# Edge-phase constants held in PSUM: the column ramp and message bias move to bank 5, and the layernorm nodes' PSUM work narrows to bank 4

A Trainium2 kernel in raw Bass, reviewed for correctness before it was run.

## The reference

~~~python
import numpy as np
import jax
import jax.numpy as jnp
def _softmax(x, axis=-1):
    return jax.nn.softmax(x, axis=axis)
def _gelu(x):
    return jax.nn.gelu(x, approximate=True)
def _silu(x):
    return jax.nn.silu(x)
def _sigmoid(x):
    return jax.nn.sigmoid(x)
def _layernorm(x, axis=-1, eps=1e-05):
    m = jnp.mean(x, axis=axis, keepdims=True)
    v = jnp.var(x, axis=axis, keepdims=True)
    return (x - m) / jnp.sqrt(v + eps)
def _scatter_add(tgt, idx, src, axis=0):
    return tgt.at[idx].add(src)
def _segment_sum(src, seg, n):
    return jax.ops.segment_sum(src, seg, n)
kernel_name = 'mk_gnn_resnorm_d2_gnn_r8_b2e21c'
def setup_inputs(seed: int=0):
    np.random.seed(seed)
    _w = jnp.asarray
    def _rec_inputs():
        import jax
        import jax.numpy as jnp
        _gk = jax.random.key(seed)
        x = -0.000202 + 1 * jax.random.normal(jax.random.fold_in(_gk, 1), (12500, 128), jnp.float32)
        _s = jax.random.randint(jax.random.fold_in(_gk, 2), (100000,), 0, 12500, jnp.int32)
        _d = jax.random.randint(jax.random.fold_in(_gk, 3), (100000,), 0, 12500, jnp.int32)
        _loop = jnp.arange(12500, dtype=jnp.int32)
        src = jnp.concatenate([_s, _d, _loop])
        dst = jnp.concatenate([_d, _s, _loop])
        _o = jnp.argsort(dst, stable=True)
        src = src[_o]
        dst = dst[_o]
        edge_type_8 = jax.random.randint(jax.random.fold_in(_gk, 13), (212500,), 0, 8, jnp.int32)
        edge_weight = jax.random.uniform(jax.random.fold_in(_gk, 14), (212500,), jnp.float32, 0.0, 1)
        return (x, src, dst, edge_type_8, edge_weight)
    x, src, dst, edge_type_8, edge_weight = _rec_inputs()
    def _L0_gnn_setup():
        import jax, jax.numpy as jnp
        import numpy as np
        N_NODES = 6250
        N_EDGES = 75000
        D_IN = 128
        D_OUT = 128
        key = jax.random.key(seed)
        k = jax.random.split(key, 6)
        node_feats = jax.random.normal(k[0], (N_NODES, D_IN), dtype=jnp.float32)
        edge_feats = jax.random.uniform(k[1], (N_EDGES,), dtype=jnp.float32)
        src = jax.random.randint(k[2], (N_EDGES,), 0, N_NODES, dtype=jnp.int32)
        dst = jax.random.randint(k[3], (N_EDGES,), 0, N_NODES, dtype=jnp.int32)
        W_msg = jax.random.normal(k[4], (D_IN, D_IN), dtype=jnp.float32) * (1.0 / np.sqrt(D_IN))
        b_msg = jnp.zeros((D_IN,), dtype=jnp.float32)
        W_out = jax.random.normal(k[5], (D_IN, D_OUT), dtype=jnp.float32) * (1.0 / np.sqrt(D_IN))
        b_out = jnp.zeros((D_OUT,), dtype=jnp.float32)
        return {'node_feats': node_feats, 'edge_feats': edge_feats, 'src': src, 'dst': dst, 'W_msg': W_msg, 'b_msg': b_msg, 'W_out': W_out, 'b_out': b_out}
    _L0_gnn_all = _L0_gnn_setup()
    _L0_gnn_in = {k: v for k, v in _L0_gnn_all.items() if k in ('W_msg', 'b_msg', 'W_out', 'b_out')}
    del _L0_gnn_all
    def _L1_gnn_setup():
        import jax, jax.numpy as jnp
        import numpy as np
        N_ENT = 12500
        def _rgcn_layer(x, W, SW, b, src, dst, rel):
            xt = jnp.einsum('nd,rde->rne', x, W)
            msg = xt[rel, src]
            agg = jax.ops.segment_sum(msg, dst, num_segments=x.shape[0])
            return jax.nn.relu(agg + x @ SW + b)
        key = jax.random.key(seed)
        ks = jax.random.split(key, 8)
        d, R, E = (128, 8, 75000)
        scale = 1.0 / np.sqrt(d)
        return {'entity_emb': jax.random.normal(ks[0], (N_ENT, d), dtype=jnp.float32), 'w1': jax.random.normal(ks[1], (R, d, d), dtype=jnp.float32) * scale, 'sl1': jax.random.normal(ks[2], (d, d), dtype=jnp.float32) * scale, 'b1': jnp.zeros((d,), dtype=jnp.float32), 'w2': jax.random.normal(ks[3], (R, d, d), dtype=jnp.float32) * scale, 'sl2': jax.random.normal(ks[4], (d, d), dtype=jnp.float32) * scale, 'b2': jnp.zeros((d,), dtype=jnp.float32), 'edge_index': jax.random.randint(ks[5], (2, E), 0, N_ENT, dtype=jnp.int64), 'edge_type': jax.random.randint(ks[6], (E,), 0, R, dtype=jnp.int64)}
    _L1_gnn_all = _L1_gnn_setup()
    _L1_gnn_in = {k: v for k, v in _L1_gnn_all.items() if k in ('w1', 'sl1', 'b1', 'w2', 'sl2', 'b2')}
    del _L1_gnn_all
    return {'x': x, 'src': src, 'dst': dst, 'edge_type_8': edge_type_8, 'edge_weight': edge_weight, 'L0_gnn_W_msg': _L0_gnn_in['W_msg'], 'L0_gnn_b_msg': _L0_gnn_in['b_msg'], 'L0_gnn_W_out': _L0_gnn_in['W_out'], 'L0_gnn_b_out': _L0_gnn_in['b_out'], 'L1_gnn_w1': _L1_gnn_in['w1'], 'L1_gnn_sl1': _L1_gnn_in['sl1'], 'L1_gnn_b1': _L1_gnn_in['b1'], 'L1_gnn_w2': _L1_gnn_in['w2'], 'L1_gnn_sl2': _L1_gnn_in['sl2'], 'L1_gnn_b2': _L1_gnn_in['b2']}
def reference(x, src, dst, edge_type_8, edge_weight, L0_gnn_W_msg, L0_gnn_b_msg, L0_gnn_W_out, L0_gnn_b_out, L1_gnn_w1, L1_gnn_sl1, L1_gnn_b1, L1_gnn_w2, L1_gnn_sl2, L1_gnn_b2):
    import jax
    import jax.numpy as jnp
    def _L0_gnn_ref(node_feats, edge_feats, src, dst, W_msg, b_msg, W_out, b_out):
        import jax, jax.numpy as jnp
        import numpy as np
        N_NODES = 6250
        N_EDGES = 75000
        D_IN = 128
        D_OUT = 128
        edge_in = node_feats[src] * edge_feats[:, None]
        msg = jax.nn.relu(edge_in @ W_msg + b_msg)
        agg = jax.ops.segment_sum(msg, dst, num_segments=node_feats.shape[0])
        return jax.nn.relu(agg @ W_out + b_out)
    def _L1_gnn_ref(entity_emb, w1, sl1, b1, w2, sl2, b2, edge_index, edge_type):
        import jax, jax.numpy as jnp
        import numpy as np
        N_ENT = 12500
        def _rgcn_layer(x, W, SW, b, src, dst, rel):
            xt = jnp.einsum('nd,rde->rne', x, W)
            msg = xt[rel, src]
            agg = jax.ops.segment_sum(msg, dst, num_segments=x.shape[0])
            return jax.nn.relu(agg + x @ SW + b)
        src, dst = (edge_index[0], edge_index[1])
        x = _rgcn_layer(entity_emb, w1, sl1, b1, src, dst, edge_type)
        x = _rgcn_layer(x, w2, sl2, b2, src, dst, edge_type)
        return x
    edge_index = jnp.stack([src, dst])
    x = _layernorm(x + _L0_gnn_ref(x, edge_weight, src, dst, L0_gnn_W_msg, L0_gnn_b_msg, L0_gnn_W_out, L0_gnn_b_out), axis=-1)
    x = _layernorm(x + _L1_gnn_ref(x, L1_gnn_w1, L1_gnn_sl1, L1_gnn_b1, L1_gnn_w2, L1_gnn_sl2, L1_gnn_b2, edge_index, edge_type_8), axis=-1)
    return x
_drawn_inputs = setup_inputs
def setup_inputs(seed=0):
    import zlib
    import numpy as np
    out = dict(_drawn_inputs(seed))
    spreads = {'L0_gnn_b_msg': (0.0, 0.1),
     'L0_gnn_b_out': (0.0, 0.1),
     'L1_gnn_b1': (0.0, 0.493),
     'L1_gnn_b2': (0.0, 0.8)}
    factors = {}
    for name, (base, spread) in spreads.items():
        noise = np.random.default_rng([zlib.crc32(name.encode()), seed]).standard_normal(out[name].shape)
        drawn = base * np.exp(spread * noise) if base else spread * noise
        out[name] = jnp.asarray(drawn.astype(out[name].dtype))
    for name, factor in factors.items():
        out[name] = (out[name] * factor).astype(out[name].dtype)
    return out
~~~

## The kernel before

This version passed the check below.

Parts that the change does not touch are left out, as marked.

~~~python
from contextlib import ExitStack
import concourse.bass as bass
from concourse import mybir
P = 128
F32 = mybir.dt.float32
I32 = mybir.dt.int32
ALU = mybir.AluOpType
ACT = mybir.ActivationFunctionType
AX = mybir.AxisListType.X
UNROLL = 4
TPG = 8
HALF = TPG // 2
GROUP = TPG * P
ROWS = 104
NO_NODE = float(1 << 20)
LN_EPS = 1e-5
class Block:
    def __init__(self, b, first, u):
        self.b = b
        self.n = b + first
        self.u = u % UNROLL
class At:
# ... lines 23 to 50 left out
def build(nc, x, src, dst, edge_type, edge_weight, W_msg, b_msg, W_out, b_out,
          w1, sl1, b1, w2, sl2, b2, out):
    N, D = x.shape
    E = src.shape[0]
    R = w1.shape[0]
    assert D == P
    BLOCKS = -(-N // P)
    NP = BLOCKS * P
    TAIL = N - (BLOCKS - 1) * P
    GROUPS = -(-(-(-E // GROUP)) // UNROLL) * UNROLL
    EXTRA = -(-BLOCKS // UNROLL) * UNROLL
    SLOTS = -(-(GROUPS + EXTRA) // ROWS) * ROWS
    CHUNKS = SLOTS // ROWS
    assert GROUPS == 2 * ROWS and UNROLL % 2 == 0
    LAG = -(-(GROUPS // 2 * P - N) // P) + 1
    RD = R * D
    H = RD // 2
    ctx = ExitStack()
    with ctx:
        def sb(name, shape, dt=F32):
            return ctx.enter_context(nc.sbuf_tensor(name, shape, dt))
        def sem(name):
            return ctx.enter_context(nc.semaphore(name))
        def ring_sems(name, n):
            return [sem(f"{name}{i}") for i in range(n)]
        msg_table = nc.dram_tensor("msg_table", (N, D), F32, kind="Internal").ap()
        rel_tables = [nc.dram_tensor(f"rel_table{i}", (NP * R, D), F32, kind="Internal").ap()
                      for i in range(2)]
        x1_dram = nc.dram_tensor("x1_dram", (NP, D), F32, kind="Internal").ap()
        agg = sb("agg", [P, NP + P])
        msg_index = sb("msg_index", [P, SLOTS, TPG], I32)
        rel_index = sb("rel_index", [P, SLOTS, TPG], I32)
        place = sb("place", [P, SLOTS, TPG])
        weight = sb("weight", [P, SLOTS, TPG])
        base_row = sb("base_row", [1, SLOTS], I32)
        unfit_sb = sb("unfit_sb", [1, 1], I32)
        ident = sb("ident", [P, P])
        columns = sb("columns", [P, P])
        ones = sb("ones", [P, P])
        eps = sb("eps", [P, 1])
        wm = sb("wm", [P, D])
        wo = sb("wo", [P, D])
        bo = sb("bo", [1, D])
        bm = sb("bm", [P, D])
        wr = [sb(f"wr{i}", [P, RD]) for i in range(2)]
        ws = [sb(f"ws{i}", [P, D]) for i in range(2)]
        br = [sb(f"br{i}", [P, 1]) for i in range(2)]
        index = sb("index", [P, UNROLL, TPG], I32)
        rows = sb("rows", [P, UNROLL, TPG, D])
        onehot = sb("onehot", [P, 2, TPG, P])
        xin = sb("xin", [P, UNROLL, D])
        sums = sb("sums", [P, 2, P])
        y = sb("y", [P, 2, D])
        stats = sb("stats", [P, 2, 6])
# ... lines 105 to 109 left out
        tab = sb("tab", [P, UNROLL, RD])
        raws = [[sb(f"raw{c}_{a}", [P, GROUP], F32 if a == "weight" else I32)
                 for a in ("src", "dst", "type", "weight")] for c in range(2)]
        raw = raws[0]
        flt = [sb(f"flt_{a}", [P, GROUP]) for a in ("src", "rel", "place")]
        low = sb("low", [ROWS, CHUNKS])
        beyond = sb("beyond", [ROWS, 2])
        least = sb("least", [ROWS, 2])
        early = sb("early", [ROWS, 2])
        before = sb("before", [P, P])
        quads = rows[0:ROWS, :, :, :].rearrange("p u t (n f) -> p (u t n) f", f=4)
        sorted_dram = nc.dram_tensor("sorted_edges", (SLOTS * GROUP, 4), F32,
                                     kind="Internal").ap()
        member = sb("member", [P, BLOCKS])
        fill = sb("fill", [P, BLOCKS])
        fill_int = sb("fill_int", [P, BLOCKS], I32)
        rank = sb("rank", [P, BLOCKS])
        slot = sb("slot", [P, 1], I32)
        slot_f = sb("slot_f", [P, 1])
        quad = sb("quad", [P, 4])
        bank = [ctx.enter_context(nc.psum_tensor(f"bank{i}", [P, 512], F32)) for i in range(8)]
        ps_tab = [bank[0], bank[1]]
        ps_edge = [bank[2], bank[3]]
        ps_a = [bank[4], bank[5]]
        ps_t = [bank[6], bank[7]]
        s_const = sem("s_const")
        s_w = sem("s_w")
        s_raw = [ring_sems(f"s_raw{c}", 4) for c in range(2)]
        class LayoutSems:
            def __init__(self, name):
                self.clear = sem(f"{name}_clear")
                self.dve = sem(f"{name}_dve")
                self.flt = sem(f"{name}_flt")
                self.tr = sem(f"{name}_tr")
                self.te = sem(f"{name}_te")
                self.low = sem(f"{name}_low")
                self.cnt = sem(f"{name}_cnt")
                self.flag = sem(f"{name}_flag")
        lay, lay2 = LayoutSems("lay"), LayoutSems("lay2")
        s_quads = sem("s_quads")
        s_part = sem("s_part")
        s_partuse = sem("s_partuse")
        s_blank = sem("s_blank")
        s_blanked = sem("s_blanked")
        s_link = sem("s_link")
        s_member = sem("s_member")
        s_ranked = sem("s_ranked")
        s_quad = sem("s_quad")
        s_dealt = sem("s_dealt")
        s_start = sem("s_start")
        class NodeSems:
            def __init__(self, name, ln=False, table=False):
                if ln or not table or name == "msg":
                    self.xin = ring_sems(f"{name}_xin", UNROLL)
                    self.xuse = sem(f"{name}_xuse")
                if ln:
                    self.sums = sem(f"{name}_sums")
                    self.a = sem(f"{name}_a")
                    self.bn = sem(f"{name}_bn")
                    self.mv = sem(f"{name}_mv")
                    self.std = sem(f"{name}_std")
                    self.rstd = sem(f"{name}_rstd")
                    self.norm = sem(f"{name}_norm")
                    self.nst = ring_sems(f"{name}_nst", UNROLL)
                if table:
                    self.t = sem(f"{name}_t")
                    self.feat = sem(f"{name}_feat")
                    self.prod = sem(f"{name}_prod")
                    self.tabd = sem(f"{name}_tabd")
                    self.taba = sem(f"{name}_taba")
                    self.agg = sem(f"{name}_agg")
                    self.tst = ring_sems(f"{name}_tst", UNROLL)
        msg_sems = NodeSems("msg", table=True)
        node_sems = [NodeSems("n0", ln=True, table=True), NodeSems("n1", table=True),
                     NodeSems("n2", ln=True)]
        s_cut = sem("s_cut")
        s_pool_turn = sem("s_pool_turn")
        s_dve_turn = sem("s_dve_turn")
        s_zero = sem("s_zero")
        class EdgeSems:
            def __init__(self, name):
                self.index = sem(f"{name}_index")
                self.rows = [ring_sems(f"{name}_rows{k}", 2) for k in range(UNROLL)]
                self.hot = sem(f"{name}_hot")
                self.scaled = sem(f"{name}_scaled")
                self.relu = sem(f"{name}_relu")
                self.prod = sem(f"{name}_prod")
                self.added = sem(f"{name}_added")
        edge_main, edge_extra = EdgeSems("e"), EdgeSems("x")
        block = ctx.enter_context(nc.Block())
        IN_ORDER = 2
        LOADS = [1, 3]
        BATCHES = 8
        def load_edges(eng, c):
            if c:
                eng.wait_ge(lay.clear, 1)
            for k, a in enumerate((src, dst, edge_type, edge_weight)):
                left = min(E - c * ROWS * GROUP, ROWS * GROUP)
                full, part = divmod(left, GROUP)
                at, done = c * ROWS * GROUP, 0
                for m in ([full] if full == ROWS else [full // 16 * 16, full % 16]):
                    eng.dma_start(raws[c][k][done:done + m, :],
                                  a[at:at + m * GROUP].rearrange("(p n) -> p n", p=m)
# ... lines 213 to 223 left out
        def dve_layout(sems, chunks, sorted_edges):
            link = [0]
            def linked(ins):
                ins.then_inc(sems.dve, 1)
                link[0] += 1
                nc.vector.wait_ge(sems.dve, link[0])
            if not sorted_edges:
                for k, empty in enumerate((0, int(NO_NODE), 0, 0)):
                    ins = nc.vector.memset(raws[1][k][96:ROWS, :], empty)
                ins.then_inc(sems.clear, 1)
            f_src, f_rel, f_place = (a[0:ROWS, :] for a in flt)
            for c in range(chunks):
# ... lines 236 to 249 left out
                if not sorted_edges:
                    linked(nc.vector.tensor_scalar(f_src, f_place, float(P), None, ALU.is_ge))
                    linked(nc.vector.tensor_reduce(out=beyond[:, c:c + 1], in_=f_src, axis=AX,
                                                   op=ALU.add))
                    linked(nc.vector.tensor_tensor(out=early[:, c:c + 1], in0=low[:, c:c + 1],
                                                   in1=least[:, c:c + 1], op=ALU.is_lt))
                nc.vector.tensor_copy(f_src, e_src)
                nc.vector.scalar_tensor_tensor(out=f_rel, in0=e_src, scalar=float(R), in1=e_type,
                                               op0=ALU.mult, op1=ALU.add).then_inc(sems.flt, 1)
            nc.vector.wait_ge(sems.low, 1)
            ins = nc.vector.tensor_copy(base_row[0:1, 0:chunks * ROWS],
                                        bank[0][0:1, 0:chunks * ROWS])
            if not sorted_edges:
                nc.vector.wait_ge(sems.cnt, 1)
                ins = nc.vector.tensor_scalar(unfit_sb[0:1, 0:1], bank[1][0:1, 0:1],
                                              float(E - GROUPS * GROUP), None, ALU.add)
            ins.then_inc(sems.flag, 1)
        def pe_layout(sems, chunks, sorted_edges):
            batch = 0
            for c in range(chunks):
# ... lines 270 to 273 left out
                for a in (flt[0][0:ROWS, :], flt[1][0:ROWS, :], flt[2][0:ROWS, :], e_weight):
                    for h in range(2):
                        need(nc.tensor, sems.te, batch - 7)
                        for j in range(HALF):
                            t = h * HALF + j
                            ins = nc.tensor.transpose(bank[batch % 8][:, j * ROWS:(j + 1) * ROWS],
                                                      a[:, t * P:(t + 1) * P],
                                                      ident[0:ROWS, 0:ROWS])
                        ins.then_inc(sems.tr, 1)
                        batch += 1
            need(nc.tensor, sems.te, batch)
            for c in range(chunks):
                ins = nc.tensor.matmul(bank[0][0:1, c * ROWS:(c + 1) * ROWS], low[:, c:c + 1],
                                       ident[0:ROWS, 0:ROWS], start=True, stop=True)
            ins.then_inc(sems.low, 1)
            if not sorted_edges:
                faults = [a[:, c:c + 1] for a in (beyond, early) for c in range(chunks)]
                for i, a in enumerate(faults):
                    ins = nc.tensor.matmul(bank[1][0:1, 0:1], a, ones[0:ROWS, 0:1], start=i == 0,
                                           stop=i == len(faults) - 1)
                ins.then_inc(sems.cnt, 1)
            nc.tensor.wait_ge(sems.flag, 1)
        def act_layout(sems, chunks):
            batch = 0
            for c in range(chunks):
                for a in (msg_index, rel_index, place, weight):
                    for h in range(2):
                        nc.scalar.wait_ge(sems.tr, batch + 1)
                        nc.scalar.activation(
                            a[:, c * ROWS:(c + 1) * ROWS, h * HALF:(h + 1) * HALF],
                            bank[batch % 8][:, 0:HALF * ROWS].rearrange("p (j g) -> p g j",
                                                                        j=HALF),
                            ACT.Copy).then_inc(sems.te, 1)
                        batch += 1
            nc.scalar.wait_ge(sems.te, batch)
        EP = max(d for d in range(1, P + 1) if E % d == 0)
        TILES = E // EP
        PARTS = -(-TILES // GROUP)
        while TILES % PARTS:
            PARTS += 1
        PT = TILES // PARTS
# ... lines 315 to 330 left out
        def dve_sort():
            v = nc.vector
            links = [0]
            def linked(ins):
                ins.then_inc(s_link, 1)
                links[0] += 1
                v.wait_ge(s_link, links[0])
# ... lines 338 to 341 left out
            for n in range(2 * PARTS):
                deal = n >= PARTS
                v.wait_ge(s_part, 4 * 16 * (n + 1))
                for k in range(3):
                    ins = v.tensor_copy(flt[k][0:EP, 0:PT], raw[k][0:EP, 0:PT])
                linked(ins)
                linked(v.tensor_scalar(raw[0][0:EP, 0:PT], raw[1][0:EP, 0:PT], P.bit_length() - 1,
                                       None, ALU.logical_shift_right))
                if n == PARTS:
                    linked(v.tensor_scalar(fill[:, :], fill[:, :], float(GROUP - 1), None,
                                           ALU.add))
                    linked(v.tensor_copy(fill_int[:, :], fill[:, :]))
                    shift = GROUP.bit_length() - 1
# ... lines 355 to 358 left out
                    v.wait_ge(s_start, 2)
                    linked(v.tensor_copy(sums[0:BLOCKS, 0, :], bank[2][0:BLOCKS, 0:P]))
                    v.sem_inc(s_start, 1)
                    v.wait_ge(s_start, 4)
                    linked(v.tensor_copy(fill[:, :], bank[3][:, 0:BLOCKS]))
                first, each = links[0], 7 if deal else 2
                with v.Fori(0, PT) as t:
                    step = [0]
                    def then(ins):
                        ins.then_inc(s_link, 1)
                        step[0] += 1
                        v.wait_ge(s_link, t * each + (first + step[0]))
                    col = bass.ds(t, 1)
                    then(v.tensor_scalar(member[0:EP, :], columns[0:EP, 0:BLOCKS],
                                         raw[0][0:EP, col], None, ALU.is_equal))
                    v.sem_inc(s_member, 1)
                    v.wait_ge(s_ranked, t + (n * PT + 1))
                    if deal:
                        then(v.tensor_tensor(out=rank[0:EP, :], in0=bank[0][0:EP, 0:BLOCKS],
                                             in1=fill[0:EP, :], op=ALU.add))
                        then(v.tensor_tensor(out=rank[0:EP, :], in0=rank[0:EP, :],
                                             in1=member[0:EP, :], op=ALU.mult))
                        then(v.tensor_reduce(out=slot_f[0:EP, :], in_=rank[0:EP, :], axis=AX,
                                             op=ALU.add))
                        then(v.tensor_copy(slot[0:EP, :], slot_f[0:EP, :]))
                        for f, a in enumerate(flt):
# ... lines 385 to 388 left out
                    then(v.tensor_tensor(out=fill[:, :], in0=fill[:, :],
                                         in1=bank[1][:, 0:BLOCKS], op=ALU.add))
                    each_is = step[0]
                assert each_is == each
                links[0] += each * PT
                v.sem_inc(s_partuse, 1)
        def pe_sort():
            p = nc.tensor
            for n in range(2 * PARTS):
                if n == PARTS:
                    p.wait_ge(s_start, 1)
                    p.transpose(bank[2][0:BLOCKS, 0:P], fill[:, :], ident[:, :]
                                ).then_inc(s_start, 1)
                    p.wait_ge(s_start, 3)
                    p.matmul(bank[3][:, 0:BLOCKS], sums[0:BLOCKS, 0, :],
                             before[0:BLOCKS, 0:BLOCKS], start=True, stop=True
                             ).then_inc(s_start, 1)
                with p.Fori(0, PT) as t:
                    p.wait_ge(s_member, t + (n * PT + 1))
                    p.matmul(bank[0][0:EP, 0:BLOCKS], before[0:EP, 0:EP], member[0:EP, :],
                             start=True, stop=True)
                    p.matmul(bank[1][:, 0:BLOCKS], ones[0:EP, :], member[0:EP, :],
                             start=True, stop=True).then_inc(s_ranked, 1)
        def pool_sort():
            g = nc.gpsimd
# ... lines 414 to 430 left out
        IDX_LEAD = 2
# ... lines 432 to 442 left out
                                 ACT.Copy).then_inc(sems.index, 1)
        def act_relu(layer, sems, st):
            if layer:
                return
            for h in range(2):
                nc.scalar.wait_ge(sems.scaled, st.n * 2 + (h + 1))
                v = rows[:, st.u, h * HALF:(h + 1) * HALF, :]
                nc.scalar.activation(v, v, ACT.Relu).then_inc(sems.relu, 1)
        def pool_gather(layer, sems, st, lead):
            table = msg_table if layer == 0 else rel_tables[layer - 1]
            nc.gpsimd.wait_ge(sems.index, st.n + 1)
            need(nc.gpsimd, sems.prod, st.n - UNROLL + 1)
            pass_waits(nc.gpsimd, s_pool_turn)
            for t in range(TPG):
                nc.gpsimd.indirect_dma_start(
                    rows[:, st.u, t, :], None, table,
                    bass.IndirectOffsetOnAxis(ap=index[:, st.u, t:t + 1], axis=0)
                ).then_inc(sems.rows[st.u][t // HALF], 16)
        def dve_group(layer, sems, st, lead):
            k = st.u % 2
            need(nc.vector, sems.prod, st.n - 1)
            nc.vector.tensor_tensor(
                out=onehot[:, k, :, :],
                in0=columns[:, :].unsqueeze(1).to_broadcast([P, TPG, P]),
                in1=group_cols(place, st, lead).rearrange("p o t -> p (o t)").unsqueeze(2)
                .to_broadcast([P, TPG, P]),
                op=ALU.is_equal).then_inc(sems.hot, 1)
            if layer == 0:
                w = group_cols(weight, st, lead)
                for h in range(2):
                    nc.vector.wait_ge(sems.rows[st.u][h], gathered(st))
                    for j in range(HALF):
                        t = h * HALF + j
                        ins = nc.vector.scalar_tensor_tensor(
                            out=rows[:, st.u, t, :], in0=rows[:, st.u, t, :],
                            scalar=w[:, 0, t:t + 1], in1=bm[:, :], op0=ALU.mult, op1=ALU.add)
                    ins.then_inc(sems.scaled, 1)
        def dve_add(sems, st, lead):
            k = st.u % 2
            base = nc.vector.value_load(base_row[0:1, at_index(st.b + lead)], min_val=0,
                                        max_val=N)
            nc.vector.wait_ge(sems.prod, st.n + 1)
            need(nc.vector, sems.added, st.n)
            window = agg[:, bass.ds(base, P)]
            nc.vector.tensor_tensor(out=window, in0=window, in1=ps_edge[k][:, 0:P],
                                    op=ALU.add).then_inc(sems.added, 1)
        def pe_group(layer, sems, st):
            k = st.u % 2
            nc.tensor.wait_ge(sems.hot, st.n + 1)
            need(nc.tensor, sems.added, st.n - 1)
            for h in range(2):
                if layer == 0:
                    nc.tensor.wait_ge(sems.relu, st.n * 2 + (h + 1))
                else:
                    nc.tensor.wait_ge(sems.rows[st.u][h], gathered(st))
                for j in range(HALF):
                    t = h * HALF + j
                    ins = nc.tensor.matmul(ps_edge[k][:, 0:P], rows[:, st.u, t, :],
                                           onehot[:, k, t, :], start=t == 0, stop=t == TPG - 1)
            ins.then_inc(sems.prod, 1)
        def edge_step(eng, layer, sems, at, per_step, groups, lead, first):
            for q in range(per_step):
# ... lines 505 to 528 left out
        QUAD = 4
        SHEET = QUAD * P
        SHEETS = -(-N // SHEET)
        CUT = (N - (SHEETS - 1) * SHEET) // QUAD
        assert N % QUAD == 0
        sheet_in = tab[:, :, 0:QUAD * D]
        sheet_out = tab[:, :, QUAD * D:2 * QUAD * D]
        sheet_feat = rows[:, 0:2, 0:QUAD, :].rearrange("p k u n -> p k (u n)")
        def parts(st):
            return CUT if isinstance(st.b, int) and st.b == SHEETS - 1 else P
        def move_sheet(eng, st, slot, dram, load, semaphores):
            r = parts(st)
# ... lines 541 to 549 left out
        def load_sheet(eng, st):
            need(eng, msg_sems.xuse, st.n - UNROLL + 1)
            move_sheet(eng, st, sheet_in, x, True, msg_sems.xin)
        def message_table(eng):
            s = msg_sems
            def emit(at):
                st = at.block(0, SHEETS)
                if eng is nc.sync and st is not None:
                    eng.wait_ge(s.tabd, st.n + 1)
                    move_sheet(eng, st, sheet_out, msg_table, False, s.tst)
                    ahead = at.block(-UNROLL, SHEETS)
                    if ahead is not None:
                        load_sheet(eng, ahead)
                if eng is nc.tensor and st is not None:
                    r = parts(st)
                    eng.wait_ge(s.xin[st.u], loaded(st))
                    if r % 16:
                        eng.wait_ge(s_cut, 16)
                    need(eng, s.feat, st.n - 1)
                    for u in range(QUAD):
                        ins = eng.transpose(ps_t[st.u % 2][:, u * P:u * P + r],
                                            sheet_in[0:r, st.u, u * D:(u + 1) * D],
                                            ident[0:r, 0:r])
                    ins.then_inc(s.xuse, 1)
                if eng is nc.scalar and st is not None:
                    eng.wait_ge(s.xuse, st.n + 1)
                    need(eng, s.prod, st.n - 1)
                    w = slice(0, parts(st))
                    to, of = (a.rearrange("p (u n) -> p u n", u=QUAD)[:, :, w]
                              for a in (sheet_feat[:, st.u % 2, :], ps_t[st.u % 2][:, :]))
                    eng.activation(to, of, ACT.Copy).then_inc(s.feat, 1)
                if eng is nc.vector and st is not None:
                    r = parts(st)
                    eng.wait_ge(s.prod, st.n + 1)
                    need(eng, s.tst[st.u], loaded(st) - 16)
                    eng.tensor_copy(sheet_out[0:r, st.u, :], ps_a[st.u % 2][0:r, :]
                                    ).then_inc(s.tabd, 1)
                st = at.block(1, SHEETS)
                if eng is nc.tensor and st is not None:
                    r = parts(st)
                    eng.wait_ge(s.feat, st.n + 1)
                    need(eng, s.tabd, st.n - 1)
                    for u in range(QUAD):
                        ins = eng.matmul(ps_a[st.u % 2][0:r, u * D:(u + 1) * D],
                                         sheet_feat[:, st.u % 2, u * P:u * P + r], wm[:, :],
                                         start=True, stop=True)
                    ins.then_inc(s.prod, 1)
            late = 1 if eng is nc.tensor else 0
            early = UNROLL if eng is nc.sync else 0
            pipeline(eng, emit, SHEETS + late, (late, SHEETS - 1 - early))
        PRODUCTS = (3, 0)
        LAST_STAGE = (4, 1, 2)
        LOAD_AHEAD = 2
        def act_nodes(layer, stage):
            sems = node_sems[layer]
            st = stage(PRODUCTS[layer] + 1) if layer < 2 else None
            if st is not None:
                k = st.u % 2
                nc.scalar.wait_ge(sems.prod, st.n + 1)
                need(nc.scalar, sems.tst[st.u], loaded(st) - 16)
                nc.scalar.activation(tab[:, st.u, H:RD], ps_tab[1][:, :], ACT.Copy
                                     ).then_inc(sems.taba, 1)
                nc.scalar.activation(agg[:, span(st)], ps_t[k][:, P:2 * P], ACT.Identity,
                                     bias=br[layer][:, :]).then_inc(sems.agg, 1)
            st = stage(0)
            if st is not None:
                k = st.u % 2
# ... lines 617 to 620 left out
                else:
                    need(nc.scalar, sems.a, st.n - 1)
                    nc.scalar.activation(sums[:, k, :], agg[:, span(st)],
                                         ACT.Copy if layer == 0 else ACT.Relu
                                         ).then_inc(sems.sums, 1)
            st = stage(3) if layer == 0 else None
            if st is not None:
                k = st.u % 2
                nc.scalar.wait_ge(sems.t, st.n + 1)
                need(nc.scalar, sems.prod, st.n - 1)
                nc.scalar.activation(feat[:, k, :], ps_t[k][:, 0:P], ACT.Copy
                                     ).then_inc(sems.feat, 1)
            st = stage(1)
            if st is not None and layer != 1:
                k = st.u % 2
                nc.scalar.wait_ge(sems.mv, st.n + 1)
                need(nc.scalar, sems.rstd, st.n - 1)
                nc.scalar.activation(std[:, k, :], mv[:, k, 1:2], ACT.Sqrt, bias=eps[:, :]
                                     ).then_inc(sems.std, 1)
        def pe_nodes(layer, stage):
            sems = node_sems[layer]
            st = stage(0) if layer != 1 else None
            if st is not None:
                k = st.u % 2
                nc.tensor.wait_ge(sems.sums, st.n + 1)
                need(nc.tensor, sems.xuse, st.n - 1)
                if layer == 0:
                    nc.tensor.matmul(ps_a[k][:, 0:D], sums[:, k, :], wo[:, :], start=True,
                                     stop=False)
                    ins = nc.tensor.matmul(ps_a[k][:, 0:D], ones[0:1, :], bo[0:1, :],
                                           start=False, stop=True)
                else:
                    ins = nc.tensor.transpose(ps_a[k][:, 0:D], sums[:, k, :], ident[:, :])
                ins.then_inc(sems.a, 1)
            st = stage(2) if layer == 0 else None
            if st is not None:
                k = st.u % 2
                nc.tensor.wait_ge(sems.norm, st.n + 1)
                need(nc.tensor, sems.feat, st.n - 1)
                need(nc.tensor, sems.agg, st.n - 1)
                nc.tensor.transpose(ps_t[k][:, 0:P], normed[:, st.u, :], ident[:, :]
                                    ).then_inc(sems.t, 1)
            st = stage(PRODUCTS[layer]) if layer < 2 else None
            if st is not None:
                k = st.u % 2
                nc.tensor.wait_ge(sems.feat, st.n + 1)
                need(nc.tensor, sems.tabd, st.n)
                need(nc.tensor, sems.agg, st.n)
                for h in range(2):
                    nc.tensor.matmul(ps_tab[h][:, :], feat[:, k, :],
                                     wr[layer][:, h * H:(h + 1) * H], start=True, stop=True)
                nc.tensor.matmul(ps_t[k][:, P:2 * P], ws[layer][:, :], feat[:, k, :],
                                 start=True, stop=True).then_inc(sems.prod, 1)
        def dve_nodes(layer, stage):
            sems = node_sems[layer]
            st = stage(PRODUCTS[layer] + 1) if layer < 2 else None
            if st is not None:
                nc.vector.wait_ge(sems.prod, st.n + 1)
                need(nc.vector, sems.tst[st.u], loaded(st) - 16)
                nc.vector.tensor_copy(tab[:, st.u, 0:H], ps_tab[0][:, :]).then_inc(sems.tabd, 1)
            st = stage(2) if layer != 1 else None
            if st is not None:
                k = st.u % 2
                nc.vector.wait_ge(sems.std, st.n + 1)
                nc.vector.reciprocal(rstd[:, k, :], std[:, k, :]).then_inc(sems.rstd, 1)
                nc.vector.wait_ge(sems.rstd, st.n + 1)
                need(nc.vector, sems.nst[st.u], loaded(st) - 16)
                if layer == 0:
                    need(nc.vector, sems.t, st.n - UNROLL + 1)
                nc.vector.tensor_scalar(normed[:, st.u, :], y[:, k, :], mv[:, k, 0:1],
                                        rstd[:, k, :], ALU.subtract, ALU.mult
                                        ).then_inc(sems.norm, 1)
            st = stage(1) if layer != 1 else None
            if st is not None:
                k = st.u % 2
                nc.vector.wait_ge(sems.xin[st.u], loaded(st))
                nc.vector.wait_ge(sems.a, st.n + 1)
                need(nc.vector, sems.norm, st.n - 1)
                nc.vector.scalar_tensor_tensor(
                    out=y[:, k, :], in0=ps_a[k][:, 0:D], scalar=0.0, in1=xin[:, st.u, :],
                    op0=ALU.max, op1=ALU.add).then_inc(sems.xuse, 1)
                nc.vector.wait_ge(sems.xuse, st.n + 1)
                nc.vector.bn_stats(stats[:, k, :], y[:, k, :]).then_inc(sems.bn, 1)
                nc.vector.wait_ge(sems.bn, st.n + 1)
                pass_waits(nc.vector, s_dve_turn)
                nc.vector.bn_aggr(mv[:, k, :], stats[:, k, :]).then_inc(sems.mv, 1)
        def sync_nodes(layer, stage):
            sems = node_sems[layer]
            st = stage(-LOAD_AHEAD) if layer != 1 else None
            if st is not None:
                r = rows_in(st) if layer == 0 else P
                need(nc.sync, sems.xuse, st.n - UNROLL + 1)
                nc.sync.dma_start(xin[0:r, st.u, :], (x if layer == 0 else x1_dram)[span(st, r), :]
                                  ).then_inc(sems.xin[st.u], 16)
            st = stage(PRODUCTS[layer] + 1) if layer < 2 else None
            if st is not None:
                nc.sync.wait_ge(sems.tabd, st.n + 1)
                nc.sync.wait_ge(sems.taba, st.n + 1)
                table = rel_tables[layer].rearrange("(n r) d -> n (r d)", r=R)
                nc.sync.dma_start(table[span(st), :], tab[:, st.u, :]).then_inc(sems.tst[st.u], 16)
            st = stage(2) if layer != 1 else None
            if st is not None:
                nc.sync.wait_ge(sems.norm, st.n + 1)
# ... lines 724 to 757 left out
        def tables_ready(eng, layer):
            if layer == 0:
                all_stored(eng, msg_sems.tst, SHEETS)
                need(eng, s_cut, 32 if CUT % 16 else 0)
            else:
# ... lines 763 to 791 left out
        weights = (
            (wm[:, :], W_msg), (wo[:, :], W_out), (bo[:, :], b_out.unsqueeze(0)),
            (bm[:, :], b_msg.partition_broadcast(P)),
            (ws[0][:, :], sl1), (ws[1][:, :], sl2),
            (br[0][:, :], b1.unsqueeze(1)), (br[1][:, :], b2.unsqueeze(1)),
            (wr[0][:, :].rearrange("p (r e) -> p r e", r=R), w1.rearrange("r d e -> d r e")),
            (wr[1][:, :].rearrange("p (r e) -> p r e", r=R), w2.rearrange("r d e -> d r e")))
        WEIGHTS = 16 * len(weights)
# ... lines 800 to 813 left out
        def _(eng):
            eng.iota(columns[:, :], [[1, P]], base=0, channel_multiplier=0,
                     allow_small_or_imprecise_dtypes=True)
            eng.iota(least[:, :], [[ROWS * P // 2, IN_ORDER]], base=P // 2 - LAG * P,
                     channel_multiplier=P // 2, allow_small_or_imprecise_dtypes=True)
            eng.memset(ones[:, :], 1.0)
            eng.memset(eps[:, :], LN_EPS)
            eng.memset(ident[:, :], 0.0).then_inc(s_const, 1)
            eng.wait_ge(s_const, 1)
            eng.affine_select(out=ident[:, :], in_=ident[:, :], compare_op=ALU.not_equal,
                              fill=1.0, base=0, pattern=[[-1, P]], channel_multiplier=1)
            eng.affine_select(out=before[:, :], in_=ones[:, :], compare_op=ALU.is_ge,
                              fill=0.0, base=-1, pattern=[[1, P]], channel_multiplier=-1
                              ).then_inc(s_const, 1)
            eng.memset(agg[:, :], 0.0).then_inc(s_zero, 1)
            unfit = window_check(eng)
            with eng.If(unfit != 0):
                pool_sort()
            layers(eng, unfit)
        @block.vector
        def _(eng):
            eng.wait_ge(s_const, 2)
            dve_layout(lay, IN_ORDER, False)
            unfit = window_check(eng)
            with eng.If(unfit != 0):
                dve_sort()
                dve_layout(lay2, CHUNKS, True)
                eng.wait_ge(lay2.te, BATCHES * CHUNKS)
                eng.wait_ge(lay2.flag, 1)
            message_table(eng)
            eng.wait_ge(s_zero, 1)
            eng.wait_ge(lay.te, BATCHES * IN_ORDER)
            eng.wait_ge(s_w, WEIGHTS)
            layers(eng, unfit)
        @block.tensor
        def _(eng):
            eng.wait_ge(s_const, 2)
            pe_layout(lay, IN_ORDER, False)
            unfit = window_check(eng)
            with eng.If(unfit != 0):
                pe_sort()
                pe_layout(lay2, CHUNKS, True)
            eng.wait_ge(s_w, WEIGHTS)
            message_table(eng)
            layers(eng, unfit)
        @block.scalar
        def _(eng):
            for to, a in weights:
                eng.dma_start(to, a).then_inc(s_w, 16)
            act_layout(lay, IN_ORDER)
            unfit = window_check(eng)
            with eng.If(unfit != 0):
                act_layout(lay2, CHUNKS)
            message_table(eng)
            eng.wait_ge(s_w, WEIGHTS)
            layers(eng, unfit)
_INS = ['x', 'src', 'dst', 'edge_type_8', 'edge_weight', 'L0_gnn_W_msg', 'L0_gnn_b_msg',
        'L0_gnn_W_out', 'L0_gnn_b_out', 'L1_gnn_w1', 'L1_gnn_sl1', 'L1_gnn_b1', 'L1_gnn_w2',
        'L1_gnn_sl2', 'L1_gnn_b2']
def kernel(**inputs):
# ... lines 874 to 879 left out
    for name in _INS:
        a = _np.ascontiguousarray(inputs[name])
        arrays[f"in_{name}_dram"] = a
        args.append(nc.dram_tensor(f"in_{name}_dram", a.shape, _mybir.dt.from_np(a.dtype),
                                   kind="ExternalInput").ap())
    args.append(nc.dram_tensor("out_0_dram", inputs["x"].shape, _mybir.dt.float32,
# ... lines 886 to 890 left out
~~~

## The change

The one-hot comparison and the message scaling each read two SBUF tensors on VectorE, so they share an SBUF read interface with GpSimd while it issues the gathers. The change copies the column ramp and the broadcast message bias into one PSUM bank after the message table is done, and those operations read their constant operand from there. To free the bank, the layernorm node stages keep one output bank instead of two, and TensorE waits for the previous block to be consumed. The message table still uses both banks under a separate name.

~~~diff
--- before.py
+++ after.py
@@ -129,10 +129,13 @@
         quad = sb("quad", [P, 4])
         bank = [ctx.enter_context(nc.psum_tensor(f"bank{i}", [P, 512], F32)) for i in range(8)]
         ps_tab = [bank[0], bank[1]]
         ps_edge = [bank[2], bank[3]]
-        ps_a = [bank[4], bank[5]]
+        ps_a = bank[4]
         ps_t = [bank[6], bank[7]]
+        ps_sheet = [bank[4], bank[5]]
+        ps_columns = bank[5][:, 0:P]
+        ps_bm = bank[5][:, P:P + D]
         s_const = sem("s_const")
         s_w = sem("s_w")
         s_raw = [ring_sems(f"s_raw{c}", 4) for c in range(2)]
         class LayoutSems:
@@ -185,8 +188,9 @@
         s_cut = sem("s_cut")
         s_pool_turn = sem("s_pool_turn")
         s_dve_turn = sem("s_dve_turn")
         s_zero = sem("s_zero")
+        s_spread = sem("s_spread")
         class EdgeSems:
             def __init__(self, name):
                 self.index = sem(f"{name}_index")
                 self.rows = [ring_sems(f"{name}_rows{k}", 2) for k in range(UNROLL)]
@@ -462,9 +466,9 @@
             k = st.u % 2
             need(nc.vector, sems.prod, st.n - 1)
             nc.vector.tensor_tensor(
                 out=onehot[:, k, :, :],
-                in0=columns[:, :].unsqueeze(1).to_broadcast([P, TPG, P]),
+                in0=ps_columns.unsqueeze(1).to_broadcast([P, TPG, P]),
                 in1=group_cols(place, st, lead).rearrange("p o t -> p (o t)").unsqueeze(2)
                 .to_broadcast([P, TPG, P]),
                 op=ALU.is_equal).then_inc(sems.hot, 1)
             if layer == 0:
@@ -474,9 +478,9 @@
                     for j in range(HALF):
                         t = h * HALF + j
                         ins = nc.vector.scalar_tensor_tensor(
                             out=rows[:, st.u, t, :], in0=rows[:, st.u, t, :],
-                            scalar=w[:, 0, t:t + 1], in1=bm[:, :], op0=ALU.mult, op1=ALU.add)
+                            scalar=w[:, 0, t:t + 1], in1=ps_bm, op0=ALU.mult, op1=ALU.add)
                     ins.then_inc(sems.scaled, 1)
         def dve_add(sems, st, lead):
             k = st.u % 2
             base = nc.vector.value_load(base_row[0:1, at_index(st.b + lead)], min_val=0,
@@ -581,17 +585,17 @@
                 if eng is nc.vector and st is not None:
                     r = parts(st)
                     eng.wait_ge(s.prod, st.n + 1)
                     need(eng, s.tst[st.u], loaded(st) - 16)
-                    eng.tensor_copy(sheet_out[0:r, st.u, :], ps_a[st.u % 2][0:r, :]
+                    eng.tensor_copy(sheet_out[0:r, st.u, :], ps_sheet[st.u % 2][0:r, :]
                                     ).then_inc(s.tabd, 1)
                 st = at.block(1, SHEETS)
                 if eng is nc.tensor and st is not None:
                     r = parts(st)
                     eng.wait_ge(s.feat, st.n + 1)
                     need(eng, s.tabd, st.n - 1)
                     for u in range(QUAD):
-                        ins = eng.matmul(ps_a[st.u % 2][0:r, u * D:(u + 1) * D],
+                        ins = eng.matmul(ps_sheet[st.u % 2][0:r, u * D:(u + 1) * D],
                                          sheet_feat[:, st.u % 2, u * P:u * P + r], wm[:, :],
                                          start=True, stop=True)
                     ins.then_inc(s.prod, 1)
             late = 1 if eng is nc.tensor else 0
@@ -642,16 +646,16 @@
             st = stage(0) if layer != 1 else None
             if st is not None:
                 k = st.u % 2
                 nc.tensor.wait_ge(sems.sums, st.n + 1)
-                need(nc.tensor, sems.xuse, st.n - 1)
+                need(nc.tensor, sems.xuse, st.n)
                 if layer == 0:
-                    nc.tensor.matmul(ps_a[k][:, 0:D], sums[:, k, :], wo[:, :], start=True,
+                    nc.tensor.matmul(ps_a[:, 0:D], sums[:, k, :], wo[:, :], start=True,
                                      stop=False)
-                    ins = nc.tensor.matmul(ps_a[k][:, 0:D], ones[0:1, :], bo[0:1, :],
+                    ins = nc.tensor.matmul(ps_a[:, 0:D], ones[0:1, :], bo[0:1, :],
                                            start=False, stop=True)
                 else:
-                    ins = nc.tensor.transpose(ps_a[k][:, 0:D], sums[:, k, :], ident[:, :])
+                    ins = nc.tensor.transpose(ps_a[:, 0:D], sums[:, k, :], ident[:, :])
                 ins.then_inc(sems.a, 1)
             st = stage(2) if layer == 0 else None
             if st is not None:
                 k = st.u % 2
@@ -696,9 +700,9 @@
                 nc.vector.wait_ge(sems.xin[st.u], loaded(st))
                 nc.vector.wait_ge(sems.a, st.n + 1)
                 need(nc.vector, sems.norm, st.n - 1)
                 nc.vector.scalar_tensor_tensor(
-                    out=y[:, k, :], in0=ps_a[k][:, 0:D], scalar=0.0, in1=xin[:, st.u, :],
+                    out=y[:, k, :], in0=ps_a[:, 0:D], scalar=0.0, in1=xin[:, st.u, :],
                     op0=ALU.max, op1=ALU.add).then_inc(sems.xuse, 1)
                 nc.vector.wait_ge(sems.xuse, st.n + 1)
                 nc.vector.bn_stats(stats[:, k, :], y[:, k, :]).then_inc(sems.bn, 1)
                 nc.vector.wait_ge(sems.bn, st.n + 1)
@@ -843,8 +847,12 @@
             message_table(eng)
             eng.wait_ge(s_zero, 1)
             eng.wait_ge(lay.te, BATCHES * IN_ORDER)
             eng.wait_ge(s_w, WEIGHTS)
+            eng.wait_ge(msg_sems.tabd, SHEETS)
+            eng.tensor_copy(ps_columns, columns[:, :])
+            eng.tensor_copy(ps_bm, bm[:, :]).then_inc(s_spread, 1)
+            eng.wait_ge(s_spread, 1)
             layers(eng, unfit)
         @block.tensor
         def _(eng):
             eng.wait_ge(s_const, 2)
~~~

## The check

The check is the build for the chip, then a run in the instruction-level simulator with its race detector on. The run must end, and the outputs must be finite and agree with the reference within bounds. The ways it can end:

A. it passes
B. a data race: two accesses to the same memory (SBUF, PSUM or DRAM) that nothing orders, a PSUM bank conflict among them
C. a semaphore race: a wait that different increments can meet, or an increment or clear that is not ordered with a wait and can change what the wait sees
D. deadlock or hang: instructions wait on each other for ever, whether the build finds the cycle, the simulator stops, or the run times out
E. NaN or inf turns up in an output or on the way
F. wrong values: finite, but they differ from the reference by more than the check allows
G. a read of memory that was never written or still holds another tile's data, or an access out of bounds
H. the build refuses the kernel: no space, an operand or instruction that the hardware rules do not allow, or a check of the builder such as low-precision accumulation
I. the chip stops the program with an error

## The review, before the run

**Bank 5 handover.** TensorE writes bank 5 during the layout transposes and on odd sheets of the message table.
- ScalarE's layout reads of the bank end before `eng.wait_ge(lay.te, BATCHES * IN_ORDER)`, which is 16. The sorted branch waits for `lay2.te` as well.
- There are 25 sheets (`SHEETS` = ceil(12500/512)). Sheet 23 is the last on bank 5 and sheet 24 the last on bank 4. VectorE waits `s.prod` at `st.n + 1` before each sheet copy, so every TensorE write to bank 5 has finished.
- Its own sheet reads are closed by `eng.wait_ge(msg_sems.tabd, SHEETS)`. Only VectorE increments `tabd`, once per sheet, and nothing clears it, so 25 is reached exactly.

**Sources of the two copies.** `columns` comes from the GpSimd iota and is covered by `s_const` at 2. `bm` comes by DMA and is covered by `s_w` at `WEIGHTS` (160), which is all ten loads.

**Copies before use.** The second copy carries `.then_inc(s_spread, 1)` and VectorE waits for 1 before `layers`. The first copy precedes it on the same in-order engine. The passing version already relies on that form: the unsignalled `tensor_copy(f_src, e_src)` comes before the signalled `scalar_tensor_tensor`.

**Bank 5 afterwards.** In `layers` the TensorE targets are `ps_tab` (0, 1), `ps_edge` (2, 3), `ps_a` (4) and `ps_t` (6, 7). Bank 5 is only read, and only by VectorE, so there is no collision and no `first_mm` there. The written bits do not affect VectorE reads. Columns 0 to 255 on all 128 partitions are written before any read.

**Bank 4 with one buffer.** TensorE at block n waits `need(nc.tensor, sems.xuse, st.n)`. Blocks 0 to n−1 have then been read by the `scalar_tensor_tensor` that increments `xuse`. VectorE reads block n after `a` reaches n+1. The old value, `st.n - 1`, would have been wrong with one bank; it was raised correctly. At n = 0 no wait is needed.
- Table to layer 0: VectorE's last sheet read precedes its `hot` increments, which TensorE awaits in the edge groups.
- Layer 0 to layer 2: TensorE waited for `norm` of block 97, which VectorE issues after reading that block.

**Deadlock, the place deserving least trust.** PE stage 0 at step s now needs VectorE stage 1 at step s, which handles block s−1.
- That VectorE stage needs `a` of block s−1 (PE step s−1), its own earlier `norm`, and an `xin` load issued at sync step s−3.
- The VectorE stages ahead of it need `prod` of block s−4 (PE step s−1) and `std` of block s−2 (ScalarE step s−1).
- ScalarE stage 0 at step s needs `a` of block s−2 only. Nothing that VectorE needs in step s requires `a` of block s, so there is no cycle.
- In layer 0 PE stage 2 already waited for same-step `norm`, so PE already tolerated a same-step dependence on VectorE. The interleaving of edges and nodes is left out of the listing. Layer 2 newly gains a same-step dependence; it looks to share that order.

**Operand rules.** Each changed instruction has one PSUM tensor input: `ps_columns` against `place`, and `ps_bm` against `rows` with an SBUF pointer scalar. The PSUM skill page allows one such input. The copies into PSUM are fp32, and the zero-step broadcast stays within one bank.

**Capacity and numerics.** One semaphore is added to roughly 136. No PSUM is added. The values are exact fp32 copies, so the results do not change. `columns` in SBUF stays intact for the sorting path.

**Leftover names.** Every visible `ps_a[k]` is converted, and the sheets use `ps_sheet`.

Chances: A 91%, B 3%, C 1%, D 2%, E 0.5%, F 1%, G 0.5%, H 1%, I 0%.

Forecast: A

## The result

The version passed the check. It also gave the right result on a Trainium2 chip.

## An earlier try

An earlier version of this change failed with a data race:

~~~text
PsumBankConflict: PSUM bank conflict (core 0): DVE READ(bank2) and the earlier PE WRITE(bank2) both use PSUM bank 2, partitions 0-31, and nothing orders them: the earlier instruction is PE instruction #274 and engine DVE is only synchronized with PE instructions through #270. Two engines may not access one 2048-byte PSUM bank within the same 32-partition quadrant at the same time, reads included and whether or not their bytes overlap (here partitions 0-127 on PE and 0-127 on DVE): the bank is one single-ported RAM per partition and the hardware does not arbitrate. On trn2 the NEFF runs to completion and NRT reports TRAINIUM_NC_ERROR_TYPE_PSUM_COLLISION (NRT_EXEC_COMPLETED_WITH_ERR, code 1004), a colliding read can return corrupted data and a colliding Activation or DVE write is mostly dropped; measured for every pairing of a PE write, an Activation read or write and a DVE read or write in one block, clean across quadrants and across banks. Order the two with a semaphore wait, or put them on different banks. (neuron-cc's scheduler fences such pairs, in a pass concourse does not run; Tile serializes the accesses to each PSUM bank.)
[cut]
~~~

From that version to this one:

~~~diff
--- before.py
+++ after.py
@@ -124,22 +124,23 @@
         fill = sb("fill", [P, BLOCKS])
         fill_int = sb("fill_int", [P, BLOCKS], I32)
         rank = sb("rank", [P, BLOCKS])
         slot = sb("slot", [P, 1], I32)
         slot_f = sb("slot_f", [P, 1])
         quad = sb("quad", [P, 4])
         bank = [ctx.enter_context(nc.psum_tensor(f"bank{i}", [P, 512], F32)) for i in range(8)]
         ps_tab = [bank[0], bank[1]]
         ps_edge = [bank[2], bank[3]]
-        ps_a = [bank[4], bank[5]]
+        ps_a = bank[4]
         ps_t = [bank[6], bank[7]]
-        ps_columns = bank[2][:, 256:256 + P]
-        ps_bm = bank[3][:, 256:256 + D]
+        ps_sheet = [bank[4], bank[5]]
+        ps_columns = bank[5][:, 0:P]
+        ps_bm = bank[5][:, P:P + D]
         s_const = sem("s_const")
         s_w = sem("s_w")
         s_raw = [ring_sems(f"s_raw{c}", 4) for c in range(2)]
         class LayoutSems:
             def __init__(self, name):
                 self.clear = sem(f"{name}_clear")
                 self.dve = sem(f"{name}_dve")
                 self.flt = sem(f"{name}_flt")
                 self.tr = sem(f"{name}_tr")
@@ -579,27 +580,27 @@
                     need(eng, s.prod, st.n - 1)
                     w = slice(0, parts(st))
                     to, of = (a.rearrange("p (u n) -> p u n", u=QUAD)[:, :, w]
                               for a in (sheet_feat[:, st.u % 2, :], ps_t[st.u % 2][:, :]))
                     eng.activation(to, of, ACT.Copy).then_inc(s.feat, 1)
                 if eng is nc.vector and st is not None:
                     r = parts(st)
                     eng.wait_ge(s.prod, st.n + 1)
                     need(eng, s.tst[st.u], loaded(st) - 16)
-                    eng.tensor_copy(sheet_out[0:r, st.u, :], ps_a[st.u % 2][0:r, :]
+                    eng.tensor_copy(sheet_out[0:r, st.u, :], ps_sheet[st.u % 2][0:r, :]
                                     ).then_inc(s.tabd, 1)
                 st = at.block(1, SHEETS)
                 if eng is nc.tensor and st is not None:
                     r = parts(st)
                     eng.wait_ge(s.feat, st.n + 1)
                     need(eng, s.tabd, st.n - 1)
                     for u in range(QUAD):
-                        ins = eng.matmul(ps_a[st.u % 2][0:r, u * D:(u + 1) * D],
+                        ins = eng.matmul(ps_sheet[st.u % 2][0:r, u * D:(u + 1) * D],
                                          sheet_feat[:, st.u % 2, u * P:u * P + r], wm[:, :],
                                          start=True, stop=True)
                     ins.then_inc(s.prod, 1)
             late = 1 if eng is nc.tensor else 0
             early = UNROLL if eng is nc.sync else 0
             pipeline(eng, emit, SHEETS + late, (late, SHEETS - 1 - early))
         PRODUCTS = (3, 0)
         LAST_STAGE = (4, 1, 2)
         LOAD_AHEAD = 2
@@ -640,26 +641,26 @@
                 need(nc.scalar, sems.rstd, st.n - 1)
                 nc.scalar.activation(std[:, k, :], mv[:, k, 1:2], ACT.Sqrt, bias=eps[:, :]
                                      ).then_inc(sems.std, 1)
         def pe_nodes(layer, stage):
             sems = node_sems[layer]
             st = stage(0) if layer != 1 else None
             if st is not None:
                 k = st.u % 2
                 nc.tensor.wait_ge(sems.sums, st.n + 1)
-                need(nc.tensor, sems.xuse, st.n - 1)
+                need(nc.tensor, sems.xuse, st.n)
                 if layer == 0:
-                    nc.tensor.matmul(ps_a[k][:, 0:D], sums[:, k, :], wo[:, :], start=True,
+                    nc.tensor.matmul(ps_a[:, 0:D], sums[:, k, :], wo[:, :], start=True,
                                      stop=False)
-                    ins = nc.tensor.matmul(ps_a[k][:, 0:D], ones[0:1, :], bo[0:1, :],
+                    ins = nc.tensor.matmul(ps_a[:, 0:D], ones[0:1, :], bo[0:1, :],
                                            start=False, stop=True)
                 else:
-                    ins = nc.tensor.transpose(ps_a[k][:, 0:D], sums[:, k, :], ident[:, :])
+                    ins = nc.tensor.transpose(ps_a[:, 0:D], sums[:, k, :], ident[:, :])
                 ins.then_inc(sems.a, 1)
             st = stage(2) if layer == 0 else None
             if st is not None:
                 k = st.u % 2
                 nc.tensor.wait_ge(sems.norm, st.n + 1)
                 need(nc.tensor, sems.feat, st.n - 1)
                 need(nc.tensor, sems.agg, st.n - 1)
                 nc.tensor.transpose(ps_t[k][:, 0:P], normed[:, st.u, :], ident[:, :]
                                     ).then_inc(sems.t, 1)
@@ -694,19 +695,19 @@
                                         rstd[:, k, :], ALU.subtract, ALU.mult
                                         ).then_inc(sems.norm, 1)
             st = stage(1) if layer != 1 else None
             if st is not None:
                 k = st.u % 2
                 nc.vector.wait_ge(sems.xin[st.u], loaded(st))
                 nc.vector.wait_ge(sems.a, st.n + 1)
                 need(nc.vector, sems.norm, st.n - 1)
                 nc.vector.scalar_tensor_tensor(
-                    out=y[:, k, :], in0=ps_a[k][:, 0:D], scalar=0.0, in1=xin[:, st.u, :],
+                    out=y[:, k, :], in0=ps_a[:, 0:D], scalar=0.0, in1=xin[:, st.u, :],
                     op0=ALU.max, op1=ALU.add).then_inc(sems.xuse, 1)
                 nc.vector.wait_ge(sems.xuse, st.n + 1)
                 nc.vector.bn_stats(stats[:, k, :], y[:, k, :]).then_inc(sems.bn, 1)
                 nc.vector.wait_ge(sems.bn, st.n + 1)
                 pass_waits(nc.vector, s_dve_turn)
                 nc.vector.bn_aggr(mv[:, k, :], stats[:, k, :]).then_inc(sems.mv, 1)
         def sync_nodes(layer, stage):
             sems = node_sems[layer]
             st = stage(-LOAD_AHEAD) if layer != 1 else None
@@ -841,18 +842,19 @@
             with eng.If(unfit != 0):
                 dve_sort()
                 dve_layout(lay2, CHUNKS, True)
                 eng.wait_ge(lay2.te, BATCHES * CHUNKS)
                 eng.wait_ge(lay2.flag, 1)
             message_table(eng)
             eng.wait_ge(s_zero, 1)
             eng.wait_ge(lay.te, BATCHES * IN_ORDER)
             eng.wait_ge(s_w, WEIGHTS)
+            eng.wait_ge(msg_sems.tabd, SHEETS)
             eng.tensor_copy(ps_columns, columns[:, :])
             eng.tensor_copy(ps_bm, bm[:, :]).then_inc(s_spread, 1)
             eng.wait_ge(s_spread, 1)
             layers(eng, unfit)
         @block.tensor
         def _(eng):
             eng.wait_ge(s_const, 2)
             pe_layout(lay, IN_ORDER, False)
             unfit = window_check(eng)
~~~

## Which parts matter

Each of these was run through the same check:

- the change without its part at lines 646 to 653 (from `need(nc.tensor, sems.xuse, st.n - 1)`) of the kernel before: was refused by the build ("IndexError: too many indices for AP: access pattern is 1-dimensional, but 2 were indexed /   line 40, in pipeline: emit(At(s - s % UNROLL, s % UNROLL)) /   line 751, in emit: node_step(eng, layer, at, LAG)")
- the change without its part at lines 700 to 847 (from `out=y[:, k, :], in0=ps_a[k][:, 0:D], scalar=0.0, in1=xin[:, st.u, :],`) of the kernel before: was refused by the build ("IndexError: too many indices for AP: access pattern is 1-dimensional, but 2 were indexed /   line 40, in pipeline: emit(At(s - s % UNROLL, s % UNROLL)) /   line 751, in emit: node_step(eng, layer, at, LAG)")

## Why

**Placement of the constants.** The earlier try decides this point. It put the column ramp in `bank[2][:, 256:256 + P]` and the bias in `bank[3][:, 256:256 + D]`, beside the edge outputs `ps_edge = [bank[2], bank[3]]`. The columns were disjoint, and the detector still reported a DVE read and a PE write of bank 2 that nothing ordered.

The code shows the gap. For group n, VectorE builds the one-hot after `need(nc.vector, sems.prod, st.n - 1)`, which covers groups up to n−2. TensorE may still be accumulating group n−1, and when n−1 is even its target is bank 2. For n = 1 the wanted value is 0, so no product is awaited. The bias in bank 3 had the same exposure in the other parity; the report printed names only bank 2. The PSUM skill page says that accesses collide by bank and quadrant, not by address.

**Bank 5 after the table.** In the version that passed, both constants sit in bank 5. In the visible code of the layer phase no TensorE or ScalarE instruction names it: relation products go to banks 0 and 1, edges to 2 and 3, the layernorm nodes' stage 0 (a transpose in layer 2) to 4, layer 0's feature transposes and the `ws` products to 6 and 7. The unordered pair therefore has no second party.

**Handover of bank 5.** Earlier users are the layout transposes, ScalarE's layout reads, and odd sheets of the message table.
- ScalarE's reads end before `eng.wait_ge(lay.te, BATCHES * IN_ORDER)`, and before the `lay2.te` wait in the sorted branch.
- TensorE's 25 sheets are done because VectorE waits for `s.prod` at `st.n + 1` before each sheet copy.
- VectorE's own sheet reads are closed by `eng.wait_ge(msg_sems.tabd, SHEETS)`.
- The new contents are complete at `eng.wait_ge(s_spread, 1)`, whose increment is attached to the second of two in-order copies.

**One node bank.** With `ps_a = bank[4]`, block n overwrites what block n−1 left. `need(nc.tensor, sems.xuse, st.n)` makes TensorE wait until VectorE has read blocks 0 to n−1. The old `st.n - 1` with one bank would not itself make TensorE's write of block 1 wait for VectorE's read of block 0. Unless the edge waits, whose order against the nodes is left out, happen to close that gap, it is a bank conflict and possibly a lost value (not run).

**No cycle.** In code order, TensorE's write of block n waits for VectorE's read of block n−1. That read waits for `a` at n, which TensorE signalled one step earlier. VectorE's stage 2, which precedes that read in the same step, needs `std` of block n−2, made by ScalarE a step earlier. Nothing in this chain needs TensorE's block n.

**What the evidence leaves open.** Both runs with a part left out were refused by the build, because `ps_a[k][:, 0:D]` indexes a single bank as if it were a list. They show that the two sides must change together. They do not test the `need` value, the `tabd` wait or the `s_spread` wait by itself. Whether the `tabd` wait is strictly required was not run. The step order of edges and nodes is in lines left out; that it does not hang rests on the run having ended.

## On a chip

The version gave the right result on a Trainium2 chip, so correctness there has been observed for the run reported. Whether reading the constants from PSUM shortens the edge phase, by keeping VectorE off the read interface it shares with GpSimd, rests on nothing shown: no timing is given.

## The review in hindsight

The forecast of a pass was right. The deciding step was listing every TensorE target in `layers` (0, 1; 2, 3; 4; 6, 7) and finding that "Bank 5 is only read, and only by VectorE". That is the property the earlier try lacked with banks 2 and 3.

The second deciding step was checking the single node bank against `need(nc.tensor, sems.xuse, st.n)` and noting that the old value "would have been wrong with one bank". It then followed the tighter wait through VectorE's stage order to rule out a cycle. The passing run agrees with this, though no run isolates that wait.

The remark that layer 2's order "looks to share" layer 0's was marked as resting on lines left out, which was fair. No real flaw is seen.

## What to carry to other kernels

When a constant moves into PSUM, choose a bank that no other engine touches while the constant is read. Free columns in a bank that TensorE is still writing are not enough, as the bank 2 report shows. When two alternating banks become one, check the writer's wait again: it must cover the previous block's read, not the one before that. Rename on both the producer's and the consumer's side, since a leftover index into what was a list failed the build here.
